# A change to a kernel

A Trainium2 kernel in raw Bass for eight cores. Each change is traced through the code before it is run; then its result is given, and at the end why.

## The inputs

From the reference program:

~~~python
kernel_name = 'mk_macaron_d1_jaxref_1024_e9ab5f'
~~~

The reference program's inputs, by name, type and shape, before any split over the cores:

~~~text
L0_attn_x: float32 [4, 4096, 1024]
L0_attn_A_log: float32 [128]
L0_attn_B_w: float32 [128, 1024]
L0_attn_B_b: float32 [128]
L0_attn_C_w: float32 [1024, 128]
L0_attn_C_b: float32 [1024]
L0_attn_norm_g: float32 [1024]
L0_attn_norm_b: float32 [1024]
L0_attn_ff1_w: float32 [512, 1536]
L0_attn_ff1_b: float32 [512]
L0_attn_ff2_w: float32 [512, 1536]
L0_attn_ff2_b: float32 [512]
L0_attn_ta_w: float32 [512, 1536]
L0_attn_ta_b: float32 [512]
L0_attn_tb_w: float32 [512, 1536]
L0_attn_tb_b: float32 [512]
L0_attn_out_w: float32 [1024, 512]
L0_attn_out_b: float32 [1024]
L0_ffn_w1: float32 [4096, 1024]
L0_ffn_conv_w: float32 [4096, 1, 3]
L0_ffn_conv_b: float32 [4096]
L0_ffn_w2: float32 [1024, 4096]
~~~

## The kernel

This version passes the check below. Parts that the changes do not touch are left out, as marked.

~~~python
import numpy as np
import concourse.bass as bass
import concourse.mybir as mybir
from concourse.bass_utils import run_bass_kernel_spmd
F32 = mybir.dt.float32
BF16 = mybir.dt.bfloat16
FP16 = mybir.dt.float16
FP8 = mybir.dt.float8e4
I32 = mybir.dt.int32
U8 = mybir.dt.uint8
AF = mybir.ActivationFunctionType
ALU = mybir.AluOpType
AX = mybir.AxisListType
ds = bass.ds
P = 128
S = 4096
D = 1024
DC = 8
HD = 4096
HC = 32
NS = 128
H = 512
KC = 4
LN_EPS = 1e-05
MAGIC = 1.5 * 2.0 ** 23
QOFF = 1536.0
LN1E8 = 18.420680743952367
XROWS = 2304
WLEN = 2176
YR = 48
T = 256
NG1, NG2 = 18, 17
NT1, NT2 = 9, 8
CN = 228
CL = 9
CW = 17
SJC = 230
ROUND_SLOT = {16: 0, 18: 1, 23: 2, 24: 3, 27: 4, 28: 5, 30: 6, 31: 7}
class Rows:
    def __init__(self, sp, i):
        self.group = sp.alloc_register()
        self.res = sp.alloc_register()
        sp.reg_mov(self.group, i * (4 * XROWS * D))
        sp.reg_mov(self.res, i * (4 * XROWS * D) + 4 * D)
        top = (2 * XROWS - P) * D * 4
        self.group_at = bass.RuntimeValue.of_register_unchecked(self.group, min_val=0, max_val=top)
        self.res_at = bass.RuntimeValue.of_register_unchecked(self.res, min_val=0, max_val=top)
def build_nc():
    nc = bass.Bass('TRN2', target_bir_lowering=False)
    dve, act, pe, pool, sp = nc.vector, nc.scalar, nc.tensor, nc.gpsimd, nc.sync
    def ext(name, shape, dt=F32):
        return nc.dram_tensor(name, shape, dt, kind='ExternalInput').ap()
    xall = ext('xall', [2 * XROWS * D])
    xbytes = xall.tensor.bitcast(U8)
# ... lines 55 to 69 left out
    obr = ext('obr', [1, D])
    ident = ext('ident', [P, P])
    pcore = ext('pcore', [P, 8])
    basebuf = nc.dram_tensor('basebuf', [XROWS, D], F32, kind='Internal').ap()
    x2buf = nc.dram_tensor('x2buf', [WLEN, D], F32, kind='Internal').ap()
    out = nc.dram_tensor('out', [2048, D], F32, kind='ExternalOutput').ap()
    size = {F32: 4, BF16: 2, FP16: 2, FP8: 1, I32: 4}
    top = [0]
    def at(name, offset, shape, dt=F32):
        n = size[dt]
        for k in shape[1:]:
            n *= k
        top[0] = max(top[0], offset + n)
        return nc.alloc_sbuf_tensor_at(name, shape, dt, offset=offset)
    O = 16512
# ... lines 85 to 88 left out
    RAW = O
    YB = O
    y = at('y', O, [P, YR, T])
    O += YR * T * 4
    QB = O
    q = at('q', O, [P, 3, HC, P], FP16)
    O += 3 * HC * P * 2
    XQT = O
# ... lines 97 to 100 left out
    xg = []
# ... lines 102 to 104 left out
    xqb = at('xqb', O, [P, D], BF16)
    O += D * 2
    x1t = []
# ... lines 108 to 110 left out
    MB = O
    M = at('M', O, [P, 4, T])
# ... lines 113 to 119 left out
    E = O
# ... lines 121 to 128 left out
    hC = at('hC', E, [P, KC, CN * CL], BF16)
    ow = at('ow', E + 16640, [P, KC, D], BF16)
    obhl = at('obhl', E + 24832, [P, D], BF16)
    Wp = at('Wp', E + 27200, [P, 1536], BF16)
    ab_ = {1: at('ab1', E + 23104, [P, 4, T]), 2: at('ab2', E + 26880, [P, 4, T])}
    O = E + 26880 + 4096
    raw = [at('raw0', W2Q + 16384, [P, HD])]
    for i in range(7):
        raw.append(at(f'raw{i + 1}', RAW + i * 16384, [P, HD]))
    Wh = at('Wh', YB, [P, KC, 1536], BF16)
    tbS1 = at('tbS1', YB + 12288, [P, 2, H])
    taS = at('taS', XQT, [P, KC, H])
    tbS0 = at('tbS0', XQT + 8192, [P, 2, H])
    wt = at('wt', YB + 16384, [P, WLEN])
    st_ = at('states', YB + 16384 + 8704, [P, WLEN + 4])
    sJ = at('sJ', YB + 16384 + 8704 + 8736, [P, CL, SJC], BF16)
    GB = YB + 16384 + 8704 + 8736 + 4160
    gate = [[at(f'gate{i}{j}', GB + (3 * j + i) * 928, [P, CN]) for j in range(2)] for i in range(3)]
    mixd = [at(f'mixd{j}', GB + 5568 + j * 928, [P, CN]) for j in range(2)]
    mixu = [at(f'mixu{j}', GB + 5568 + 1856 + j * 928, [P, CN]) for j in range(2)]
    assert GB + 5568 + 3712 <= YB + YR * T * 4
    hcur = [at(f'hcur{j}', MB + j * 1824, [P, KC, CN], BF16) for j in range(2)]
    def small(name, cols, dt=F32):
        nonlocal O
        t = at(name, O, [P, cols], dt)
        O += (cols * size[dt] + 31) // 32 * 32
        return t
    negc = small('negc', P, FP16)
    sel = small('sel', P, BF16)
# ... lines 158 to 176 left out
    cmag = small('cmag', 1)
    qoff = small('qoff', 1)
    chalf = small('chalf', 2)
# ... lines 180 to 183 left out
    m2h = small('m2h', 1)
    amx = small('amx', 2)
    ysc = small('ysc', 2)
    yrr = small('yrr', 2)
    scol = small('scol', 6)
    pbn = small('pbn', 12)
    pmv = small('pmv', 4)
    pco = small('pco', 4)
    ptm = small('ptm', 2)
    pam = small('pam', 1)
    psc = small('psc', 4)
    mbn = small('mbn', 12)
    mmv = small('mmv', 4)
    mve = small('mve', 2)
    mtm = small('mtm', 2)
    mrk = small('mrk', 4)
    mnm = small('mnm', 4)
# ... lines 201 to 205 left out
    bank = [nc.alloc_psum_tensor(f'bank{i}', [P, 512], F32) for i in range(8)]
    pA = bank[0:4]
    pB = bank[4:6]
    pT = bank[6]
    pM = bank[7]
    pTb = pT[:].bitcast(BF16)
    sem = nc.alloc_semaphore
# ... lines 213 to 233 left out
    pstat_part = sem('pstat_part')
    pstat_done = sem('pstat_done')
    pcoef_part = sem('pcoef_part')
    pcoef_done = sem('pcoef_done')
    xc_done = sem('xc_done')
    pamax_done = sem('pamax_done')
    pax = sem('pax')
    rnd_done = sem('rnd_done')
    xq_done = sem('xq_done')
    pT_done = sem('pT_done')
# ... lines 244 to 255 left out
    wp_done = sem('wp_done')
    op_done = sem('op_done')
    opadd_done = sem('opadd_done')
    xg_in = [sem('xg_in0'), sem('xg_in1')]
    xr_in = [sem('xr_in0'), sem('xr_in1')]
    st_out = [sem('st_out0'), sem('st_out1')]
    x2_out = [sem('x2_out0'), sem('x2_out1')]
    wx_in = sem('wx_in')
    whx_in = sem('whx_in')
    whta_in = sem('whta_in')
    whtb_in = [sem('whtb_in0'), sem('whtb_in1')]
    iota_done = sem('iota_done')
    exp_done = sem('exp_done')
    ssm = sem('ssm')
# ... lines 270 to 294 left out
    ob_in = sem('ob_in')
    ob_split = sem('ob_split')
    SMALL = 7
    SHIFT = -MAGIC
# ... lines 299 to 316 left out
    def weights_pool():
        pool.dma_start(CwT[:], Cwi.rearrange('(c p) n -> p c n', p=P)).then_inc(cw_in, 16)
    def weights_pe():
        pe.wait_ge(setup, 1)
        pe.transpose(pM[:, 0:P], lnb[:], idf[:]).then_inc(setup_pe, 1)
        pe.wait_ge(wmean, 1)
        pe.matmul(pM[:, 0:1], ones[:], tot[:], start=True, stop=True).then_inc(wmean_mm, 1)
        pe.wait_ge(bw_in, 16)
        pe.wait_ge(small_in, 16 * SMALL)
# ... lines 326 to 330 left out
        pe.wait_ge(setup, 3)
        pe.matmul(pM[:, 0:1], ones[:], tot[:], start=True, stop=True).then_inc(wmean_mm, 1)
    def weights_act():
        act.wait_ge(early_in, 48)
        act.activation(acol[:], lna[:], AF.Sigmoid).then_inc(setup_act, 1)
        act.wait_ge(setup_act, 1)
        act.activation(lna[:], acol[:], AF.Ln).then_inc(setup_act, 1)
        for c in range(16):
            act.wait_ge(wmean, 4 if c < 8 else 8)
            act.activation(raw[c % 8][:], raw[c % 8][:], AF.Identity, bias=cmag[:], scale=rw[:, c // 8:c // 8 + 1]).then_inc(wscaled, 1)
    def weights_dve():
        dve.memset(negc[:], -QOFF)
# ... lines 343 to 355 left out
        dve.wait_ge(setup_pe, 1)
        dve.tensor_reduce(lnmx[:], pM[:, 0:P], AX.X, ALU.max).then_inc(need_part, 1)
        dve.wait_ge(need_part, 1)
        dve.tensor_scalar(need[:], lnmx[:], 1921.0, -104.0, ALU.mult, ALU.is_gt).then_inc(need_part, 1)
# ... lines 360 to 364 left out
        for w in range(2):
            for c in range(8):
                dve.wait_ge(w_in[c], 16 * (w + 1))
                dve.tensor_reduce(asum[:, c:c + 1], raw[c][:], AX.X, ALU.add, apply_absolute_value=True).then_inc(absum, 1)
            dve.wait_ge(absum, 8 * (w + 1))
            dve.tensor_reduce(tot[:], asum[:], AX.X, ALU.add).then_inc(wmean, 1)
            dve.wait_ge(wmean_mm, w + 1)
            dve.tensor_scalar(mw[:, w:w + 1], pM[:, 0:1], 1.0 / (HD * D), 1e-05, ALU.mult, ALU.max).then_inc(wmean, 1)
            dve.wait_ge(wmean, 4 * w + 2)
            dve.reciprocal(rw[:, w:w + 1], mw[:, w:w + 1]).then_inc(wmean, 1)
            if w == 0:
                dve.wait_ge(small_in, 16 * SMALL)
                dve.tensor_scalar(convws[:], convws[:], mw[:, 0:1], None, ALU.mult).then_inc(wmean, 1)
                dve.tensor_copy(cbb[:], cbs[:])
                dve.wait_ge(bw_in, 16)
                for c in range(DC):
                    dve.tensor_scalar(Bwp[:, c, :], bwt32[:, c, :], gcol[:, c:c + 1], None, ALU.mult)
                dve.wait_ge(setup_pe, 2)
                dve.tensor_tensor(bbc[:], pM[:, 0:1], bbs[:], ALU.add).then_inc(setup, 1)
            else:
                dve.tensor_scalar(m2h[:], mw[:, 1:2], 0.5, None, ALU.mult).then_inc(wmean, 1)
            for c in range(8):
                n = 8 * w + c + 1
                dve.wait_ge(wscaled, n)
                dve.tensor_scalar(raw[c][:], raw[c][:], MAGIC + 1.0, MAGIC - 1.0, ALU.min, ALU.max).then_inc(wclip, 1)
                dve.wait_ge(wclip, n)
                if w == 0:
                    dve.tensor_scalar(w1q[:, c, :], raw[c][:], SHIFT, None, ALU.add, saturate=False).then_inc(wq_done, 1)
                else:
                    dve.tensor_scalar(w2q[:, 4 * c:4 * c + 4, :], raw[c][:].rearrange('p (k d) -> p k d', k=4), SHIFT, None,
                                      ALU.add, saturate=False).then_inc(wq_done, 1)
    NT = {1: NT1, 2: NT2}
    NG = {1: NG1, 2: NG2}
    def width(ph, j):
        return 128 if ph == 1 and j == 8 else T
    def halves(ph, t):
        return width(ph, t) // P
    def rows(ph, g):
        return 2 if ph == 2 and g == 16 else P
    def yslots(n, w):
        s0 = n % YR
        return y[:, s0:s0 + 4, 0:w]
    def x_load(ph, xw, g):
        if not 0 <= g < NG[ph]:
            return
        if g >= 2:
            sp.wait_ge(xq_done, g - 1)
        if ph == 1:
            sp.dma_start(xg[g % 2][:].bitcast(U8), bass.AP(xbytes, xw.group_at, [[4 * D, P], [1, 4 * D]])).then_inc(xg_in[g % 2], 16)
            sp.reg_add(xw.group, xw.group, 4 * P * D)
        else:
            n = rows(2, g)
            sp.dma_start(xg[g % 2][0:n, :], basebuf[126 + P * g:126 + P * g + n, :]).then_inc(xg_in[g % 2], 16)
    def x2_store(g):
        n = rows(2, g)
        sp.wait_ge(opadd_done, 2 * g + 2)
        sp.dma_start(x2buf[P * g:P * g + n, :], xg[g % 2][0:n, :]).then_inc(x2_out[g % 2], 16)
    def res_load(ph, xw, m):
        if m >= 2:
            sp.wait_ge(st_out[m % 2], 16 * (m // 2))
        if ph == 1:
            sp.dma_start(x1t[m % 2][:].bitcast(U8), bass.AP(xbytes, xw.res_at, [[4 * D, P], [1, 4 * D]])).then_inc(xr_in[m % 2], 16)
            sp.reg_add(xw.res, xw.res, 4 * P * D)
        else:
            sp.wait_ge(x2_out[m % 2], 16 * (m // 2 + 1))
            sp.wait_ge(x2_out[(m + 1) % 2], 16 * ((m + 1) // 2 + 1))
            sp.dma_start(x1t[m % 2][:], x2buf[P * m + 1:P * m + 1 + P, :]).then_inc(xr_in[m % 2], 16)
    def row_store(ph, m):
        if ph == 1:
            sp.wait_ge(base_done, m + 1)
            sp.dma_start(basebuf[P * m:P * m + P, :], x1t[m % 2][:]).then_inc(st_out[m % 2], 16)
        else:
            sp.wait_ge(evac_done, 2 * m + 2)
            sp.dma_start(out[P * m:P * m + P, :], x1t[m % 2][:]).then_inc(st_out[m % 2], 16)
    def ffn_sp(ph, xw):
        nt, ng = NT[ph], NG[ph]
        nm = 17 if ph == 1 else 16
        for gg in (0, 2):
            x_load(ph, xw, gg)
            x_load(ph, xw, gg + 1)
            if ph == 2:
                x2_store(gg)
                x2_store(gg + 1)
        x_load(ph, xw, 4)
        for j in range(nt + 3):
            if 0 <= 2 * (j - 3) + 1 < nm and j >= 3:
                row_store(ph, 2 * (j - 3) + 1)
            if 0 <= 2 * (j - 2) + 1 < nm and j >= 2:
                res_load(ph, xw, 2 * (j - 2) + 1)
            x_load(ph, xw, 2 * j + 5)
            if ph == 2 and 2 * j + 4 < ng:
                x2_store(2 * j + 4)
            if j >= 2 and 2 * (j - 2) < nm:
                row_store(ph, 2 * (j - 2))
            x_load(ph, xw, 2 * j + 6)
            if ph == 2 and 2 * j + 5 < ng:
                x2_store(2 * j + 5)
            if j >= 1 and 2 * (j - 1) < nm:
                res_load(ph, xw, 2 * (j - 1))
        sp.wait_ge(st_out[0], 16 * ((nm + 1) // 2))
        sp.wait_ge(st_out[1], 16 * (nm // 2))
    def ffn_pe(ph):
        nt, ng = NT[ph], NG[ph]
        n_p = n_m = 0
        pm_sem, pm_val = None, 0
        def turn_x(g):
            nonlocal n_p
            n = rows(ph, g)
            pe.wait_ge(xq_done, g + 1)
            if n_p:
                pe.wait_ge(xqT_done, n_p)
            if n_m:
                pe.wait_ge(xnT_done, n_m)
            for c in range(DC):
                tr = pe.transpose(pTb[:, c * P:c * P + n], xqb[0:n, c * P:(c + 1) * P], idb[0:n, 0:n])
            tr.then_inc(pT_done, 1)
            n_p += 1
        def turn_xn(m):
            nonlocal n_m
            pe.wait_ge(xn_done, m + 1)
            if n_p:
                pe.wait_ge(xqT_done, n_p)
            if n_m:
                pe.wait_ge(xnT_done, n_m)
            for c in range(DC):
                tr = pe.transpose(pTb[:, c * P:(c + 1) * P], xn[:, c * P:(c + 1) * P], idb[:])
            tr.then_inc(mT_done, 1)
            n_m += 1
        def project_b(m):
            nonlocal pm_sem, pm_val
            pe.wait_ge(xnT_done, m + 1)
            if pm_val:
                pe.wait_ge(pm_sem, pm_val)
            for c in range(DC):
                mm = pe.matmul(pM[:, 0:P], Bwp[:, c, :], xnT[:, c, :], start=c == 0, stop=c == DC - 1)
            mm.then_inc(bproj_done, 1)
            pm_sem, pm_val = bsb_done, m + 1
        def project_out(g, h):
            nonlocal pm_sem, pm_val
            n = rows(2, g)
            if g == 0 and h == 0:
                pe.wait_ge(hc_done, CL)
                pe.wait_ge(ow_in, 16)
                pe.wait_ge(ob_split, 4)
            if pm_val:
                pe.wait_ge(pm_sem, pm_val)
            for b in range(KC):
                pe.matmul(pM[0:n, :], hC[:, b, P * g:P * g + n], ow[:, b, 512 * h:512 * h + 512], start=b == 0, stop=False)
            pe.matmul(pM[0:n, :], sel[:, 0:n], obhl[:, 512 * h:512 * h + 512], start=False, stop=True).then_inc(op_done, 1)
            pm_sem, pm_val = opadd_done, 2 * g + h + 1
        for gg in (0, 2):
            if ph == 2:
                project_out(gg, 0)
                project_out(gg, 1)
                project_out(gg + 1, 0)
                project_out(gg + 1, 1)
            turn_x(gg)
            turn_x(gg + 1)
        for j in range(nt + 2):
            tw = width(ph, j)
            t = j - 2
            for k in range(HC):
                if j < nt:
                    n = HC * j + k
# ... lines 529 to 542 left out
                if 0 <= t and i < 2 * halves(ph, t):
# ... lines 544 to 555 left out
                    if k % 8 == 7:
                        pe.matmul(pB[e % 2][:], negc[:], S2[:, 512 * h:512 * h + 512], start=False, stop=True).then_inc(b_done, 1)
                if ph == 2 and k == 1 and 2 * j + 4 < ng:
                    project_out(2 * j + 4, 0)
# ... lines 560 to 563 left out
                if k == 8 and 1 <= j <= nt:
                    pe.wait_ge(fold_done, j)
                    if pm_val:
                        pe.wait_ge(pm_sem, pm_val)
                    for g in range(halves(ph, j - 1)):
                        tr = pe.transpose(pM[:, g * P:(g + 1) * P], rep[:, g, :], idf[:])
# ... lines 570 to 586 left out
                if k == 23 and ph == 1 and 1 <= j <= 8:
# ... lines 588 to 590 left out
                    if pm_val:
                        pe.wait_ge(pm_sem, pm_val)
                    for c in range(DC):
                        pe.matmul(pM[:, 0:256], CwT[:, c, :], wtmp[:, c, :], start=c == 0, stop=c == DC - 1)
# ... lines 595 to 603 left out
                    project_b(2 * (j - 2))
    def ffn_act(ph):
        nt, ng = NT[ph], NG[ph]
        def round_x(g):
            act.wait_ge(pamax_done, g + 1)
            n = rows(ph, g)
            act.activation(xg[g % 2][0:n, :], xg[g % 2][0:n, :], AF.Identity, bias=cmag[0:n, :],
                           scale=psc[0:n, 2 * (g % 2) + 1:2 * (g % 2) + 2]).then_inc(rnd_done, 1)
        def place_x(g):
            act.wait_ge(pT_done, g + 1)
            n = rows(ph, g)
            src = pTb.rearrange('p (c t) -> p c t', t=P)
            t, c0 = g // 2, P * (g % 2)
            if g % 2 == 1:
                act.activation(xqT[t % 3][:, :, c0:c0 + n], src[:, :, 0:n], AF.Identity).then_inc(xqT_done, 1)
            else:
                if t < nt:
                    act.activation(xqT[t % 3][:, :, c0:c0 + n], src[:, :, 0:n], AF.Identity)
                if t >= 1:
                    w = width(ph, t - 1)
                    ev = act.activation(xqT[(t - 1) % 3][:, :, w:w + 2], src[:, :, 0:2], AF.Identity)
                    ev.then_inc(xqT_done, 1)
                else:
                    act.activation(xqT[2][:, 0:1, 0:2], src[:, 0:1, 0:2], AF.Identity).then_inc(xqT_done, 1)
        def silu(t, b):
            act.wait_ge(conv_done, HC * t + 4 * b + 4)
            v = yslots(HC * t + 4 * b, width(ph, t))
            act.activation(v, v, AF.Silu).then_inc(silu_done, 1)
        def absolute(t, b):
            act.wait_ge(silu_done, 8 * t + b + 1)
            if b == 0:
                if t:
                    act.wait_ge(fold_done, t)
            else:
                if 7 * t + b - 1:
                    act.wait_ge(max_done, 7 * t + b - 1)
            w = width(ph, t)
            dst = ab_[ph] if b else M
            act.activation(dst[:, :, 0:w], yslots(HC * t + 4 * b, w), AF.Abs).then_inc(abs_done, 1)
        def round_y(t, b):
            act.wait_ge(scaled_done, 8 * t + b + 1)
            if t >= 1:
                act.wait_ge(b_done, 4 * (t - 1) + 2)
            w = width(ph, t)
            src = yslots(HC * t + 4 * b, w).rearrange('p k (g t) -> p k g t', t=P)
            step = 1 + t % 2
            dst = q[:, 0:(w // P - 1) * step + 1:step, 4 * b:4 * b + 4, :].rearrange('p g k t -> p k g t')
            act.activation(dst, src, AF.Identity, bias=qoff[:]).then_inc(round_done, 1)
        def place_xn(m):
            act.wait_ge(mT_done, m + 1)
            if m >= 1:
                act.wait_ge(bproj_done, m)
            act.activation(xnT[:].rearrange('p c t -> p (c t)'), pTb, AF.Identity).then_inc(xnT_done, 1)
        def keep_b(m):
            act.wait_ge(bproj_done, m + 1)
            act.activation(Bsb[:, P * m:P * m + P], pM[:, 0:P], AF.Identity, bias=bbc[:]).then_inc(bsb_done, 1)
        for gg in (0, 2):
            round_x(gg)
            round_x(gg + 1)
            place_x(gg)
            place_x(gg + 1)
        for j in range(nt + 3):
            tw = width(ph, j)
            for k in range(HC):
                if k in ROUND_SLOT and 1 <= j <= nt:
                    round_y(j - 1, ROUND_SLOT[k])
                if j < nt:
# ... lines 671 to 674 left out
                    act.activation(y[:, n % YR, 0:tw], pA[n % 4][:, 1:tw + 1], AF.Identity, bias=convbs[:, k:k + 1],
                                   scale=convws[:, 3 * k + 1:3 * k + 2]).then_inc(tap_done, 1)
                if k == 1 and ph == 1 and j == 1:
                    for h in range(2):
                        act.wait_ge(s2_mm, 1)
                        act.activation(S2[:, 512 * h:512 * h + 512], pB[h][:], AF.Identity).then_inc(s2_done, 1)
                if k == 1 and ph == 1 and j >= 3 and 2 * (j - 3) < 17:
                    keep_b(2 * (j - 3))
# ... lines 683 to 694 left out
                if k == 13 and 1 <= j <= nt:
# ... lines 696 to 698 left out
                    w = width(ph, j - 1)
                    act.activation(Rb[:, 0:w], pM[:, 0:w], AF.Identity).then_inc(rb_done, 1)
                if k == 15 and 2 * j + 4 < ng:
                    round_x(2 * j + 4)
# ... lines 703 to 710 left out
    def ffn_dve(ph):
        nt, ng = NT[ph], NG[ph]
        n_st = n_pa = n_ms = n_yc = 0
        def add_out(g, h):
            n = rows(2, g)
            dve.wait_ge(op_done, 2 * g + h + 1)
            if h == 0:
                dve.wait_ge(xg_in[g % 2], 16 * (g // 2 + 1))
            v = xg[g % 2][0:n, 512 * h:512 * h + 512]
            dve.tensor_tensor(v, pM[0:n, :], v, ALU.add).then_inc(opadd_done, 1)
        def stat_x(g):
            nonlocal n_st
            n = rows(ph, g)
            if ph == 1:
                dve.wait_ge(xg_in[g % 2], 16 * (g // 2 + 1))
            else:
                dve.wait_ge(opadd_done, 2 * g + 2)
            if g >= 2:
                dve.wait_ge(pcoef_done, g - 1)
            if g:
                dve.wait_ge(pstat_done, g)
            dve.bn_stats(pbn[0:n, 0:6], xg[g % 2][0:n, 0:512])
            dve.bn_stats(pbn[0:n, 6:12], xg[g % 2][0:n, 512:1024]).then_inc(pstat_part, 1)
            n_st += 1
            dve.wait_ge(pstat_part, n_st)
            dve.bn_aggr(pmv[0:n, 2 * (g % 2):2 * (g % 2) + 2], pbn[0:n, :]).then_inc(pstat_done, 1)
        def amax_x(g):
            nonlocal n_pa
            n = rows(ph, g)
            a = 2 * (g % 2)
            dve.wait_ge(xc_done, g + 1)
            if g >= 2:
                dve.wait_ge(xq_done, g - 1)
            dve.tensor_reduce(pam[0:n, :], xg[g % 2][0:n, :], AX.X, ALU.max, apply_absolute_value=True).then_inc(pax, 1)
            n_pa += 1
            dve.wait_ge(pax, n_pa)
            dve.tensor_scalar(psc[0:n, a:a + 1], pam[0:n, :], 1e-05, 1.0 / 127.0, ALU.max, ALU.mult).then_inc(pax, 1)
            n_pa += 1
            dve.wait_ge(pax, n_pa)
            if ph == 2 and g in (0, 16):
                dve.reciprocal(psc[0:n, a + 1:a + 2], psc[0:n, a:a + 1]).then_inc(pax, 1)
                n_pa += 1
                dve.wait_ge(pax, n_pa)
                col = 2 if g == 0 else 3
                dve.tensor_tensor(psc[0:n, a:a + 1], psc[0:n, a:a + 1], pcs[0:n, col:col + 1], ALU.mult).then_inc(pamax_done, 1)
            else:
                dve.reciprocal(psc[0:n, a + 1:a + 2], psc[0:n, a:a + 1]).then_inc(pamax_done, 1)
        def take_max(t, b):
            dve.wait_ge(abs_done, 8 * t + b + 1)
            if b >= 2:
                dve.wait_ge(max_done, 7 * t + b - 1)
            w = width(ph, t)
            dve.tensor_tensor(M[:, :, 0:w], M[:, :, 0:w], ab_[ph][:, :, 0:w], ALU.max).then_inc(max_done, 1)
        def fold(t):
            w = width(ph, t)
            dve.wait_ge(max_done, 7 * t + 7)
            dve.tensor_tensor(M[:, 0:2, 0:w], M[:, 0:2, 0:w], M[:, 2:4, 0:w], ALU.max).then_inc(fold_half, 1)
            dve.wait_ge(fold_half, t + 1)
            if t:
                dve.wait_ge(repT_done, t)
            dve.tensor_tensor(rep[:].rearrange('p g t -> p (g t)')[:, 0:w], M[:, 0, 0:w], M[:, 1, 0:w], ALU.max).then_inc(fold_done, 1)
        def y_scale(t):
            nonlocal n_yc
# ... lines 774 to 776 left out
            if t:
                dve.wait_ge(rep_done, t)
            dve.tensor_reduce(amx[:, 0:ng_], pM[:, 0:ng_ * P].rearrange('p (g t) -> p g t', t=P), AX.X, ALU.max).then_inc(ychain, 1)
            n_yc += 1
            dve.wait_ge(ychain, n_yc)
            dve.tensor_scalar(ysc[:, 0:ng_], amx[:, 0:ng_], 1e-05, 1.0 / 127.0, ALU.max, ALU.mult).then_inc(ychain, 1)
            n_yc += 1
            dve.wait_ge(ychain, n_yc)
# ... lines 785 to 789 left out
        def evacuate(t, i):
            e = 4 * t + i
            g, h = i // 2, i % 2
            m = 2 * t + g
            dve.wait_ge(b_done, e + 1)
            dve.wait_ge(rep_done, t + 1)
            if h == 0:
                dve.wait_ge(xr_in[m % 2], 16 * (m // 2 + 1))
            v = x1t[m % 2][:, 512 * h:512 * h + 512]
            dve.scalar_tensor_tensor(v, pB[e % 2][:], scol[:, 2 * (t % 3) + g:2 * (t % 3) + g + 1], v, ALU.mult, ALU.add).then_inc(evac_done, 1)
        def stat_out(m, h):
            nonlocal n_ms
            dve.wait_ge(evac_done, 2 * m + h + 1)
            if m:
                dve.wait_ge(mstat_done, m)
            dve.bn_stats(mbn[:, 6 * h:6 * h + 6], x1t[m % 2][:, 512 * h:512 * h + 512]).then_inc(mstat_part, 1)
            n_ms += 1
            if h == 1:
                dve.wait_ge(mstat_part, n_ms)
                if m >= 2:
                    dve.wait_ge(mcoef_done, m - 1)
                dve.bn_aggr(mmv[:, 2 * (m % 2):2 * (m % 2) + 2], mbn[:]).then_inc(mstat_done, 1)
        def tap2(j, k):
            n = HC * j + k
            w = width(ph, j)
            v = y[:, n % YR, 0:w]
            dve.wait_ge(conv1_done, n + 1)
            dve.scalar_tensor_tensor(v, pA[n % 4][:, 2:w + 2], convws[:, 3 * k + 2:3 * k + 3], v, ALU.mult, ALU.add).then_inc(conv_done, 1)
        def fold_weights(p):
            dve.wait_ge(wfold_done, p + 1)
            dve.tensor_tensor(bcr[:, 2 * p:2 * p + 2], pM[:, 256:258], gbs[:, 2 * p:2 * p + 2], ALU.add)
            if p < 4:
                dve.tensor_copy(Wp[:, 256 * p:256 * p + 256], pM[:, 0:256]).then_inc(wp_done, 1)
            elif p < 6:
                dve.tensor_scalar(wta[:, 256 * (p - 4):256 * (p - 3)], pM[:, 0:256], 0.1, None, ALU.mult).then_inc(wp_done, 1)
            else:
                dve.wait_ge(wp_done, p - 1)
                dve.tensor_tensor(Wp[:, 1024 + 256 * (p - 6):1024 + 256 * (p - 5)], pM[:, 0:256], wta[:, 256 * (p - 6):256 * (p - 5)],
                                  ALU.add).then_inc(wp_done, 1)
        for gg in (0, 2):
            for g in (gg, gg + 1):
                if ph == 2:
                    add_out(g, 0)
                    add_out(g, 1)
                stat_x(g)
            amax_x(gg)
            amax_x(gg + 1)
        for j in range(nt + 3):
            tw = width(ph, j)
            t = j - 2
            for k in range(HC):
                if j < nt:
                    n = HC * j + k
                    v = y[:, n % YR, 0:tw]
                    dve.wait_ge(tap_done, n + 1)
                    dve.scalar_tensor_tensor(v, pA[n % 4][:, 0:tw], convws[:, 3 * k:3 * k + 1], v, ALU.mult, ALU.add).then_inc(conv1_done, 1)
                    if k:
                        tap2(j, k - 1)
# ... lines 848 to 887 left out
                    stat_out(2 * t + 1, 0)
                if k == 27 and 2 * j + 5 < ng:
                    amax_x(2 * j + 5)
    def ffn_pool(ph):
        nt, ng = NT[ph], NG[ph]
        n_pc = n_mc = 0
        def coef_x(g):
            nonlocal n_pc
            n = rows(ph, g)
            a = 2 * (g % 2)
            ve, tm, rs = ptm[0:n, 0:1], ptm[0:n, 1:2], pco[0:n, a:a + 1]
            pool.wait_ge(pstat_done, g + 1)
            if g >= 2:
                pool.wait_ge(xc_done, g - 1)
            pool.tensor_scalar(ve, pmv[0:n, a + 1:a + 2], LN_EPS, None, ALU.add).then_inc(pcoef_part, 1)
            pool.wait_ge(pcoef_part, n_pc + 1)
            pool.tensor_tensor(rs, ve, chalf[0:n, 0:1], ALU.pow).then_inc(pcoef_part, 1)
            pool.wait_ge(pcoef_part, n_pc + 2)
            pool.tensor_tensor(tm, rs, rs, ALU.mult).then_inc(pcoef_part, 1)
            pool.wait_ge(pcoef_part, n_pc + 3)
            pool.tensor_tensor(tm, tm, ve, ALU.mult).then_inc(pcoef_part, 1)
            pool.wait_ge(pcoef_part, n_pc + 4)
            pool.tensor_scalar(tm, tm, -0.5, 1.5, ALU.mult, ALU.add).then_inc(pcoef_part, 1)
            pool.wait_ge(pcoef_part, n_pc + 5)
            pool.tensor_tensor(rs, rs, tm, ALU.mult).then_inc(pcoef_part, 1)
            pool.wait_ge(pcoef_part, n_pc + 6)
            pool.tensor_scalar(pco[0:n, a + 1:a + 2], pmv[0:n, a:a + 1], rs, -1.0, ALU.mult, ALU.mult).then_inc(pcoef_done, 1)
            n_pc += 6
        def center(g):
            n = rows(ph, g)
            a = 2 * (g % 2)
            pool.wait_ge(pcoef_done, g + 1)
            if ph == 2:
                pool.wait_ge(x2_out[g % 2], 16 * (g // 2 + 1))
            pool.tensor_scalar(xg[g % 2][0:n, :], xg[g % 2][0:n, :], pco[0:n, a:a + 1], pco[0:n, a + 1:a + 2],
                               ALU.mult, ALU.add).then_inc(xc_done, 1)
        def norm_out(m):
            a = 2 * (m % 2)
            pool.wait_ge(mcoef_done, m + 1)
            if m >= 1:
                pool.wait_ge(mT_done, m)
            pool.tensor_scalar(xn[:], x1t[m % 2][:], mrk[:, a + 1:a + 2], mnm[:, a + 1:a + 2], ALU.mult, ALU.add).then_inc(xn_done, 1)
        def base_out(m):
            a = 2 * (m % 2)
            pool.wait_ge(xn_done, m + 1)
            pool.tensor_scalar(x1t[m % 2][:], x1t[m % 2][:], mop[:, m % 2:m % 2 + 1], mnm[:, a:a + 1], ALU.mult, ALU.add).then_inc(base_done, 1)
        def quant_x(g):
            n = rows(ph, g)
            a = 2 * (g % 2)
            pool.wait_ge(rnd_done, g + 1)
            if g >= 1:
                pool.wait_ge(pT_done, g)
            pool.tensor_scalar(xqb[0:n, :], xg[g % 2][0:n, :], SHIFT, psc[0:n, a:a + 1], ALU.add, ALU.mult).then_inc(xq_done, 1)
        def coef_out(m):
            nonlocal n_mc
            a = 2 * (m % 2)
            mean, var = mmv[:, a:a + 1], mmv[:, a + 1:a + 2]
            rk = mrk[:, a:a + 2]
            pool.wait_ge(mstat_done, m + 1)
            if m >= 2:
                pool.wait_ge(base_done, m - 1)
            pool.tensor_scalar(mve[:, 0:1], var, LN_EPS, None, ALU.add)
            pool.tensor_scalar(mve[:, 1:2], var, 1.0 + LN_EPS, LN_EPS * LN_EPS, ALU.mult, ALU.add).then_inc(mcoef_part, 1)
            pool.wait_ge(mcoef_part, n_mc + 1)
            pool.tensor_tensor(rk, mve[:], chalf[:], ALU.pow).then_inc(mcoef_part, 1)
            pool.wait_ge(mcoef_part, n_mc + 2)
            pool.tensor_tensor(mtm[:], rk, rk, ALU.mult).then_inc(mcoef_part, 1)
            pool.wait_ge(mcoef_part, n_mc + 3)
            pool.tensor_tensor(mtm[:], mtm[:], mve[:], ALU.mult).then_inc(mcoef_part, 1)
            pool.wait_ge(mcoef_part, n_mc + 4)
            pool.tensor_scalar(mtm[:], mtm[:], -0.5, 1.5, ALU.mult, ALU.add).then_inc(mcoef_part, 1)
            pool.wait_ge(mcoef_part, n_mc + 5)
            pool.tensor_tensor(rk, rk, mtm[:], ALU.mult).then_inc(mcoef_part, 1)
            pool.wait_ge(mcoef_part, n_mc + 6)
            pool.tensor_scalar(mop[:, m % 2:m % 2 + 1], mrk[:, a:a + 1], 1.0, None, ALU.add)
            pool.tensor_scalar(mnm[:, a:a + 2], rk, mean, -1.0, ALU.mult, ALU.mult).then_inc(mcoef_done, 1)
            n_mc += 6
        def scale_y(t, b):
            w = width(ph, t)
            if b == 0:
                pool.wait_ge(rb_done, t + 1)
            v = yslots(HC * t + 4 * b, w)
            pool.tensor_tensor(v, v, Rb[:, 0:w].unsqueeze(1).to_broadcast([P, 4, w]), ALU.mult).then_inc(scaled_done, 1)
        if ph == 1:
            pool.wait_ge(setup, 3)
            pool.dma_start(wtmp[:], Wx4[:, 0:256].rearrange('(c p) m -> p c m', p=P)).then_inc(wx_in, 16)
        for gg in (0, 2):
            coef_x(gg)
            center(gg)
            coef_x(gg + 1)
            center(gg + 1)
            quant_x(gg)
            quant_x(gg + 1)
        for j in range(nt + 2):
            t = j - 1
            if ph == 1 and 2 <= j <= 8:
                pool.wait_ge(wfold_done, j - 1)
                pool.dma_start(wtmp[:], Wx4[:, 256 * (j - 1):256 * j].rearrange('(c p) m -> p c m', p=P)).then_inc(wx_in, 16)
            if ph == 1 and j == nt:
# ... lines 987 to 1019 left out
    def ssm_pool():
        pool.wait_ge(round_done, 8 * NT1)
        pool.iota(wt[:], [[1, WLEN]], channel_multiplier=0, allow_small_or_imprecise_dtypes=True).then_inc(iota_done, 1)
        pool.wait_ge(cw_in, 16)
        pool.wait_ge(wx_in, 128)
        pool.wait_ge(whx_in, 16)
        pool.wait_ge(whta_in, 16)
        pool.wait_ge(whtb_in[0], 16)
        pool.wait_ge(whtb_in[1], 16)
        pool.dma_reset(range(wx_in.num, whtb_in[1].num + 1))
    def ssm_act():
        act.wait_ge(ssm, 3)
        act.activation(wt[:], wt[:], AF.Exp).then_inc(exp_done, 1)
# ... lines 1033 to 1056 left out
        dve.tensor_scalar(tofs[:], tofs[:], 2048.0, None, ALU.add)
        dve.tensor_copy(sJ[:], st_[:, 108:108 + CL * SJC].rearrange('p (c k) -> p k c', k=CL))
        dve.wait_ge(whx_in, 16)
    NSTEP = CW + CL
    def cfc_pool():
        pool.dma_start(ow[:], owT.rearrange('(k p) d -> p k d', p=P)).then_inc(ow_in, 16)
        pool.dma_start(x1t[0][0:1, :], obr).then_inc(ob_in, 16)
        pool.dma_start(x1t[0][32:33, :], obr).then_inc(ob_in, 16)
        hv = hC[:].rearrange('p b (c k) -> p b c k', k=CL)
        for s in range(CW, NSTEP):
            pool.wait_ge(h_done, 4 * s + 4)
            pool.tensor_copy(hv[:, :, :, s - CW], hcur[s % 2][:]).then_inc(hc_done, 1)
    def cfc_pe():
        for s in range(NSTEP):
# ... lines 1071 to 1073 left out
            def cols(i):
                c0 = 512 * (i % 3) + P * (i // 3)
                return slice(c0, c0 + P)
# ... lines 1077 to 1100 left out
    def cfc_act():
        for s in range(NSTEP):
            for i in range(12):
                n = 12 * s + i
                b, f = i // 3, i % 3
                act.wait_ge(gate_mm, n + 1)
                if n >= 6:
                    act.wait_ge(h_done, (n - 6) // 3 + 1)
                act.activation(gate[f][b % 2][:], bank[n % 8][:, 0:CN], AF.Tanh, bias=bcr[:, 4 * f + b:4 * f + b + 1],
                               scale=0.5 if f == 2 else 1.0).then_inc(gate_done, 1)
    def cfc_dve():
        for s in range(NSTEP):
            for b in range(4):
# ... lines 1114 to 1116 left out
                dve.wait_ge(gate_done, 3 * n + 2)
                dve.tensor_tensor(mixd[b % 2][:], f2[:], f1[:], ALU.subtract).then_inc(mix_d, 1)
                dve.wait_ge(gate_done, 3 * n + 3)
                dve.wait_ge(mix_d, n + 1)
# ... lines 1121 to 1124 left out
                if s in (CW - CL, CW):
                    c = 1 if s == CW - CL else 0
                    dve.scalar_tensor_tensor(hh, mixu[b % 2][:], 0.5, f1[:], ALU.mult, ALU.add).then_inc(mix_h, 1)
                    dve.wait_ge(mix_h, b + 1 + (4 if s == CW else 0))
                    dve.tensor_tensor(hh[:, c:c + 1], hh[:, c:c + 1], pcs[:, 4:5], ALU.mult).then_inc(h_done, 1)
                else:
                    dve.scalar_tensor_tensor(hh, mixu[b % 2][:], 0.5, f1[:], ALU.mult, ALU.add).then_inc(h_done, 1)
    def bias_dve():
        ob32 = x1t[0]
        dve.memset(obhl[:], 0.0).then_inc(ob_split, 1)
        dve.wait_ge(ob_split, 1)
        dve.wait_ge(ob_in, 32)
        dve.tensor_copy(obhl[0:1, :], ob32[0:1, :])
        dve.tensor_copy(obhl[32:33, :], ob32[32:33, :]).then_inc(ob_split, 1)
        dve.wait_ge(ob_split, 2)
        dve.tensor_tensor(ob32[32:33, :], ob32[32:33, :], obhl[32:33, :], ALU.subtract).then_inc(ob_split, 1)
        dve.wait_ge(ob_split, 3)
        dve.tensor_copy(obhl[32:33, :], ob32[32:33, :]).then_inc(ob_split, 1)
    weights_sp()
    weights_pool()
# ... lines 1145 to 1173 left out
    def arr(name):
        return np.asarray(inputs[name], f32)
# ... lines 1176 to 1179 left out
    def cols(v, n):
        return np.ascontiguousarray(v.reshape(n, P).T)
# ... lines 1182 to 1219 left out
def kernel(**inputs):
    in_maps = _prep_inputs(inputs)
    nc = build_nc()
    res = run_bass_kernel_spmd(nc, in_maps, core_ids=list(range(8)))
    full = np.empty((4, S, D), np.float32)
    for c in range(8):
        b, hf = c // 2, c % 2
        full[b, 2048 * hf:2048 * (hf + 1), :] = np.asarray(res.results[c]['out'])
    return full
~~~

## The check

Each version is built for the chip and then run in the instruction-level simulator with its race detector on. The run must end, and the outputs must be finite and agree with the reference within bounds. A version can fail by a data race, a semaphore race, a deadlock, NaN or inf, wrong values, a read of memory that it has not written, or a refusal by the build. The simulator fills memory that was never written with NaN and refuses most reads of bytes that still belong to an earlier tile.

## Change 1, to the kernel above

~~~diff
--- before.py
+++ after.py
@@ -187,11 +187,11 @@
     yrr = small('yrr', 2)
     scol = small('scol', 6)
     pbn = small('pbn', 12)
-    pmv = small('pmv', 4)
-    pco = small('pco', 4)
-    ptm = small('ptm', 2)
+    pmv = small('pmv', 8)
+    pco = small('pco', 8)
+    ptm = small('ptm', 4)
     pam = small('pam', 1)
-    psc = small('psc', 4)
+    psc = small('psc', 8)
     mbn = small('mbn', 12)
     mmv = small('mmv', 4)
     mve = small('mve', 2)
@@ -260,6 +260,8 @@
     xr_in = [sem('xr_in0'), sem('xr_in1')]
     st_out = [sem('st_out0'), sem('st_out1')]
     x2_out = [sem('x2_out0'), sem('x2_out1')]
+    xh_in = [sem('xh_in0'), sem('xh_in1')]
+    xh_out = [sem('xh_out0'), sem('xh_out1')]
     wx_in = sem('wx_in')
     whx_in = sem('whx_in')
     whta_in = sem('whta_in')
@@ -401,33 +403,45 @@
         return width(ph, t) // P
     def rows(ph, g):
         return 2 if ph == 2 and g == 16 else P
+    def xbuf(g):
+        return x1t[g - 2] if g in (2, 3) else xg[g % 2]
+    def x_in(g):
+        return xh_in[g - 2] if g in (2, 3) else xg_in[g % 2]
+    def x2_stored(g):
+        return xh_out[g - 2] if g in (2, 3) else x2_out[g % 2]
+    def x_turn(g):
+        return 1 if g < 4 else g // 2
     def yslots(n, w):
         s0 = n % YR
         return y[:, s0:s0 + 4, 0:w]
+    def out_bank(g, h):
+        return (pA + pB + [pM, pT])[2 * g + h] if g < 4 else pM
     def x_load(ph, xw, g):
         if not 0 <= g < NG[ph]:
             return
-        if g >= 2:
-            sp.wait_ge(xq_done, g - 1)
+        if g >= 4:
+            sp.wait_ge(xq_done, g - 3 if g < 6 else g - 1)
         if ph == 1:
-            sp.dma_start(xg[g % 2][:].bitcast(U8), bass.AP(xbytes, xw.group_at, [[4 * D, P], [1, 4 * D]])).then_inc(xg_in[g % 2], 16)
+            sp.dma_start(xbuf(g)[:].bitcast(U8), bass.AP(xbytes, xw.group_at, [[4 * D, P], [1, 4 * D]])).then_inc(x_in(g), 16)
             sp.reg_add(xw.group, xw.group, 4 * P * D)
         else:
             n = rows(2, g)
-            sp.dma_start(xg[g % 2][0:n, :], basebuf[126 + P * g:126 + P * g + n, :]).then_inc(xg_in[g % 2], 16)
+            sp.dma_start(xbuf(g)[0:n, :], basebuf[126 + P * g:126 + P * g + n, :]).then_inc(x_in(g), 16)
     def x2_store(g):
         n = rows(2, g)
         sp.wait_ge(opadd_done, 2 * g + 2)
-        sp.dma_start(x2buf[P * g:P * g + n, :], xg[g % 2][0:n, :]).then_inc(x2_out[g % 2], 16)
+        sp.dma_start(x2buf[P * g:P * g + n, :], xbuf(g)[0:n, :]).then_inc(x2_stored(g), 16)
     def res_load(ph, xw, m):
         if m >= 2:
             sp.wait_ge(st_out[m % 2], 16 * (m // 2))
+        else:
+            sp.wait_ge(xq_done, m + 3)
         if ph == 1:
             sp.dma_start(x1t[m % 2][:].bitcast(U8), bass.AP(xbytes, xw.res_at, [[4 * D, P], [1, 4 * D]])).then_inc(xr_in[m % 2], 16)
             sp.reg_add(xw.res, xw.res, 4 * P * D)
         else:
-            sp.wait_ge(x2_out[m % 2], 16 * (m // 2 + 1))
-            sp.wait_ge(x2_out[(m + 1) % 2], 16 * ((m + 1) // 2 + 1))
+            sp.wait_ge(x2_stored(m), 16 * x_turn(m))
+            sp.wait_ge(x2_stored(m + 1), 16 * x_turn(m + 1))
             sp.dma_start(x1t[m % 2][:], x2buf[P * m + 1:P * m + 1 + P, :]).then_inc(xr_in[m % 2], 16)
     def row_store(ph, m):
         if ph == 1:
@@ -439,12 +453,11 @@
     def ffn_sp(ph, xw):
         nt, ng = NT[ph], NG[ph]
         nm = 17 if ph == 1 else 16
-        for gg in (0, 2):
-            x_load(ph, xw, gg)
-            x_load(ph, xw, gg + 1)
-            if ph == 2:
-                x2_store(gg)
-                x2_store(gg + 1)
+        for g in range(4):
+            x_load(ph, xw, g)
+        if ph == 2:
+            for g in range(4):
+                x2_store(g)
         x_load(ph, xw, 4)
         for j in range(nt + 3):
             if 0 <= 2 * (j - 3) + 1 < nm and j >= 3:
@@ -506,20 +519,21 @@
                 pe.wait_ge(hc_done, CL)
                 pe.wait_ge(ow_in, 16)
                 pe.wait_ge(ob_split, 4)
-            if pm_val:
+            if g >= 4 and pm_val:
                 pe.wait_ge(pm_sem, pm_val)
+            dst = out_bank(g, h)
             for b in range(KC):
-                pe.matmul(pM[0:n, :], hC[:, b, P * g:P * g + n], ow[:, b, 512 * h:512 * h + 512], start=b == 0, stop=False)
-            pe.matmul(pM[0:n, :], sel[:, 0:n], obhl[:, 512 * h:512 * h + 512], start=False, stop=True).then_inc(op_done, 1)
-            pm_sem, pm_val = opadd_done, 2 * g + h + 1
-        for gg in (0, 2):
-            if ph == 2:
-                project_out(gg, 0)
-                project_out(gg, 1)
-                project_out(gg + 1, 0)
-                project_out(gg + 1, 1)
-            turn_x(gg)
-            turn_x(gg + 1)
+                pe.matmul(dst[0:n, :], hC[:, b, P * g:P * g + n], ow[:, b, 512 * h:512 * h + 512], start=b == 0, stop=False)
+            pe.matmul(dst[0:n, :], sel[:, 0:n], obhl[:, 512 * h:512 * h + 512], start=False, stop=True).then_inc(op_done, 1)
+            if dst is pM:
+                pm_sem, pm_val = opadd_done, 2 * g + h + 1
+        if ph == 2:
+            for g in range(4):
+                project_out(g, 0)
+                project_out(g, 1)
+            pe.wait_ge(opadd_done, 8)
+        for g in range(4):
+            turn_x(g)
         for j in range(nt + 2):
             tw = width(ph, j)
             t = j - 2
@@ -607,8 +621,8 @@
         def round_x(g):
             act.wait_ge(pamax_done, g + 1)
             n = rows(ph, g)
-            act.activation(xg[g % 2][0:n, :], xg[g % 2][0:n, :], AF.Identity, bias=cmag[0:n, :],
-                           scale=psc[0:n, 2 * (g % 2) + 1:2 * (g % 2) + 2]).then_inc(rnd_done, 1)
+            a = 2 * (g % 4)
+            act.activation(xbuf(g)[0:n, :], xbuf(g)[0:n, :], AF.Identity, bias=cmag[0:n, :], scale=psc[0:n, a + 1:a + 2]).then_inc(rnd_done, 1)
         def place_x(g):
             act.wait_ge(pT_done, g + 1)
             n = rows(ph, g)
@@ -657,11 +671,14 @@
         def keep_b(m):
             act.wait_ge(bproj_done, m + 1)
             act.activation(Bsb[:, P * m:P * m + P], pM[:, 0:P], AF.Identity, bias=bbc[:]).then_inc(bsb_done, 1)
-        for gg in (0, 2):
-            round_x(gg)
-            round_x(gg + 1)
-            place_x(gg)
-            place_x(gg + 1)
+        round_x(0)
+        round_x(1)
+        place_x(0)
+        place_x(1)
+        round_x(2)
+        place_x(2)
+        round_x(3)
+        place_x(3)
         for j in range(nt + 3):
             tw = width(ph, j)
             for k in range(HC):
@@ -715,33 +732,33 @@
             n = rows(2, g)
             dve.wait_ge(op_done, 2 * g + h + 1)
             if h == 0:
-                dve.wait_ge(xg_in[g % 2], 16 * (g // 2 + 1))
-            v = xg[g % 2][0:n, 512 * h:512 * h + 512]
-            dve.tensor_tensor(v, pM[0:n, :], v, ALU.add).then_inc(opadd_done, 1)
+                dve.wait_ge(x_in(g), 16 * x_turn(g))
+            v = xbuf(g)[0:n, 512 * h:512 * h + 512]
+            dve.tensor_tensor(v, out_bank(g, h)[0:n, :], v, ALU.add).then_inc(opadd_done, 1)
         def stat_x(g):
             nonlocal n_st
             n = rows(ph, g)
             if ph == 1:
-                dve.wait_ge(xg_in[g % 2], 16 * (g // 2 + 1))
+                dve.wait_ge(x_in(g), 16 * x_turn(g))
             else:
                 dve.wait_ge(opadd_done, 2 * g + 2)
-            if g >= 2:
-                dve.wait_ge(pcoef_done, g - 1)
+            if g >= 4:
+                dve.wait_ge(xc_done, g - 3)
             if g:
                 dve.wait_ge(pstat_done, g)
-            dve.bn_stats(pbn[0:n, 0:6], xg[g % 2][0:n, 0:512])
-            dve.bn_stats(pbn[0:n, 6:12], xg[g % 2][0:n, 512:1024]).then_inc(pstat_part, 1)
+            dve.bn_stats(pbn[0:n, 0:6], xbuf(g)[0:n, 0:512])
+            dve.bn_stats(pbn[0:n, 6:12], xbuf(g)[0:n, 512:1024]).then_inc(pstat_part, 1)
             n_st += 1
             dve.wait_ge(pstat_part, n_st)
-            dve.bn_aggr(pmv[0:n, 2 * (g % 2):2 * (g % 2) + 2], pbn[0:n, :]).then_inc(pstat_done, 1)
+            dve.bn_aggr(pmv[0:n, 2 * (g % 4):2 * (g % 4) + 2], pbn[0:n, :]).then_inc(pstat_done, 1)
         def amax_x(g):
             nonlocal n_pa
             n = rows(ph, g)
-            a = 2 * (g % 2)
+            a = 2 * (g % 4)
             dve.wait_ge(xc_done, g + 1)
-            if g >= 2:
-                dve.wait_ge(xq_done, g - 1)
-            dve.tensor_reduce(pam[0:n, :], xg[g % 2][0:n, :], AX.X, ALU.max, apply_absolute_value=True).then_inc(pax, 1)
+            if g >= 4:
+                dve.wait_ge(xq_done, g - 3)
+            dve.tensor_reduce(pam[0:n, :], xbuf(g)[0:n, :], AX.X, ALU.max, apply_absolute_value=True).then_inc(pax, 1)
             n_pa += 1
             dve.wait_ge(pax, n_pa)
             dve.tensor_scalar(psc[0:n, a:a + 1], pam[0:n, :], 1e-05, 1.0 / 127.0, ALU.max, ALU.mult).then_inc(pax, 1)
@@ -826,14 +843,24 @@
                 dve.wait_ge(wp_done, p - 1)
                 dve.tensor_tensor(Wp[:, 1024 + 256 * (p - 6):1024 + 256 * (p - 5)], pM[:, 0:256], wta[:, 256 * (p - 6):256 * (p - 5)],
                                   ALU.add).then_inc(wp_done, 1)
-        for gg in (0, 2):
-            for g in (gg, gg + 1):
-                if ph == 2:
-                    add_out(g, 0)
-                    add_out(g, 1)
-                stat_x(g)
-            amax_x(gg)
-            amax_x(gg + 1)
+        def quant_head(g):
+            dve.wait_ge(rnd_done, g + 1)
+            if g:
+                dve.wait_ge(pT_done, g)
+            dve.tensor_scalar(xqb[:], xbuf(g)[:], SHIFT, psc[:, 2 * g:2 * g + 1], ALU.add, ALU.mult).then_inc(xq_done, 1)
+        for g in range(4):
+            if ph == 2:
+                add_out(g, 0)
+                add_out(g, 1)
+            stat_x(g)
+        amax_x(0)
+        amax_x(1)
+        quant_head(0)
+        quant_head(1)
+        amax_x(2)
+        quant_head(2)
+        amax_x(3)
+        quant_head(3)
         for j in range(nt + 3):
             tw = width(ph, j)
             t = j - 2
@@ -891,17 +918,18 @@
     def ffn_pool(ph):
         nt, ng = NT[ph], NG[ph]
         n_pc = n_mc = 0
-        def coef_x(g):
+        def coef_x(g, c=1):
             nonlocal n_pc
             n = rows(ph, g)
-            a = 2 * (g % 2)
-            ve, tm, rs = ptm[0:n, 0:1], ptm[0:n, 1:2], pco[0:n, a:a + 1]
-            pool.wait_ge(pstat_done, g + 1)
-            if g >= 2:
-                pool.wait_ge(xc_done, g - 1)
-            pool.tensor_scalar(ve, pmv[0:n, a + 1:a + 2], LN_EPS, None, ALU.add).then_inc(pcoef_part, 1)
+            a = 2 * (g % 4)
+            z = a + 2 * c
+            ve, tm, rs = ptm[0:n, 0:c], ptm[0:n, 2:2 + c], pco[0:n, a:z:2]
+            pool.wait_ge(pstat_done, g + c)
+            if g >= 4:
+                pool.wait_ge(xc_done, g - 3)
+            pool.tensor_scalar(ve, pmv[0:n, a + 1:z:2], LN_EPS, None, ALU.add).then_inc(pcoef_part, 1)
             pool.wait_ge(pcoef_part, n_pc + 1)
-            pool.tensor_tensor(rs, ve, chalf[0:n, 0:1], ALU.pow).then_inc(pcoef_part, 1)
+            pool.tensor_tensor(rs, ve, chalf[0:n, 0:c], ALU.pow).then_inc(pcoef_part, 1)
             pool.wait_ge(pcoef_part, n_pc + 2)
             pool.tensor_tensor(tm, rs, rs, ALU.mult).then_inc(pcoef_part, 1)
             pool.wait_ge(pcoef_part, n_pc + 3)
@@ -909,18 +937,16 @@
             pool.wait_ge(pcoef_part, n_pc + 4)
             pool.tensor_scalar(tm, tm, -0.5, 1.5, ALU.mult, ALU.add).then_inc(pcoef_part, 1)
             pool.wait_ge(pcoef_part, n_pc + 5)
-            pool.tensor_tensor(rs, rs, tm, ALU.mult).then_inc(pcoef_part, 1)
-            pool.wait_ge(pcoef_part, n_pc + 6)
-            pool.tensor_scalar(pco[0:n, a + 1:a + 2], pmv[0:n, a:a + 1], rs, -1.0, ALU.mult, ALU.mult).then_inc(pcoef_done, 1)
-            n_pc += 6
+            pool.tensor_tensor(rs, rs, tm, ALU.mult).then_inc(pcoef_done, c)
+            n_pc += 5
         def center(g):
             n = rows(ph, g)
-            a = 2 * (g % 2)
+            a = 2 * (g % 4)
             pool.wait_ge(pcoef_done, g + 1)
             if ph == 2:
-                pool.wait_ge(x2_out[g % 2], 16 * (g // 2 + 1))
-            pool.tensor_scalar(xg[g % 2][0:n, :], xg[g % 2][0:n, :], pco[0:n, a:a + 1], pco[0:n, a + 1:a + 2],
-                               ALU.mult, ALU.add).then_inc(xc_done, 1)
+                pool.wait_ge(x2_stored(g), 16 * x_turn(g))
+            pool.tensor_scalar(xbuf(g)[0:n, :], xbuf(g)[0:n, :], pmv[0:n, a:a + 1], pco[0:n, a:a + 1],
+                               ALU.subtract, ALU.mult).then_inc(xc_done, 1)
         def norm_out(m):
             a = 2 * (m % 2)
             pool.wait_ge(mcoef_done, m + 1)
@@ -933,11 +959,11 @@
             pool.tensor_scalar(x1t[m % 2][:], x1t[m % 2][:], mop[:, m % 2:m % 2 + 1], mnm[:, a:a + 1], ALU.mult, ALU.add).then_inc(base_done, 1)
         def quant_x(g):
             n = rows(ph, g)
-            a = 2 * (g % 2)
+            a = 2 * (g % 4)
             pool.wait_ge(rnd_done, g + 1)
             if g >= 1:
                 pool.wait_ge(pT_done, g)
-            pool.tensor_scalar(xqb[0:n, :], xg[g % 2][0:n, :], SHIFT, psc[0:n, a:a + 1], ALU.add, ALU.mult).then_inc(xq_done, 1)
+            pool.tensor_scalar(xqb[0:n, :], xbuf(g)[0:n, :], SHIFT, psc[0:n, a:a + 1], ALU.add, ALU.mult).then_inc(xq_done, 1)
         def coef_out(m):
             nonlocal n_mc
             a = 2 * (m % 2)
@@ -971,13 +997,10 @@
         if ph == 1:
             pool.wait_ge(setup, 3)
             pool.dma_start(wtmp[:], Wx4[:, 0:256].rearrange('(c p) m -> p c m', p=P)).then_inc(wx_in, 16)
-        for gg in (0, 2):
-            coef_x(gg)
-            center(gg)
-            coef_x(gg + 1)
-            center(gg + 1)
-            quant_x(gg)
-            quant_x(gg + 1)
+        for g in (0, 2):
+            coef_x(g, 2)
+            center(g)
+            center(g + 1)
         for j in range(nt + 2):
             t = j - 1
             if ph == 1 and 2 <= j <= 8:
~~~

### Trace

1. Hunks in order.
- `pmv`, `pco`, `psc` grow from 4 to 8 columns and `ptm` from 2 to 4. This is a few dozen bytes.
- New semaphores are `xh_in[2]` and `xh_out[2]`.
- Helpers `xbuf`, `x_in`, `x2_stored`, `x_turn` and `out_bank` send groups 2 and 3 to `x1t[0]` and `x1t[1]`. The first eight output projections go to banks pA, pB, pM, pT.
- `x_load` waits only from g = 4. `x2_store` and `res_load` follow the helpers, and `res_load` for m < 2 gains `xq_done >= m + 3`.
- `ffn_sp` loads four groups, then stores four.
- `project_out` and the PE head issue eight projections, then wait `opadd_done >= 8`, then run four turns.
- The ACT head is reordered, and `psc` is indexed by g % 4.
- On DVE, `stat_x` and `amax_x` have new waits, and the new `quant_head` writes `xqb`.
- On Pool, `coef_x(g, 2)` works on two columns, increments `pcoef_done` by c and drops the product column. `center` uses subtract then multiply. The head no longer quantizes.

2. Load counts. `xg_in[0]` gets g = 0 (16) and g = 4 (32), and `x_turn(4)` = 2 asks for 32. Group 2 raises `xh_in[0]` to 16 with turn 1. Group 16 is the eighth load on `xg_in[0]` (0, 4, 6, 8, 10, 12, 14, 16), so it reaches 128, and 16 * (16 // 2) = 128. The counts agree.

3. Reuse of xg. Load 4 overwrites group 0 after `xq_done >= 1`, load 5 after 2 (group 1), load 6 after 5 (group 4), and load 16 after 15 (group 14). Each wait names the last reader of its buffer.

4. Is x1t free when residuals arrive? `res_load(0)` waits `xq_done >= 3`, the quantization of group 2, and `res_load(1)` waits 4. In phase 2 they also wait `x2_stored(0)`, `(1)` and `(2)`. For m = 3 the `x2_stored` waits are `xh_out[1]` at 16 and `x2_out[0]` at 32 (group 4). The reuse at the residual end is ordered.

5. Can the head deadlock? DVE runs amax 0, amax 1, quant 0, quant 1. Quant 1 needs `rnd_done` 2 and `pT_done` 1, and turn 0 needs only `xq_done` 1. ACT has done round 0 and 1, then place 0 and 1. Turn 1 needs `xq_done` 2 and `xqT_done` 1. Then amax 2, round 2, quant 2 (`pT_done` 2), turn 2, place 2, round 3, quant 3. No cycle appears.

6. `xq_done` now has two incrementing engines. Pool's first increment, `quant_x(4)`, waits `pT_done >= 4`. Turn 3 waited `xq_done >= 4`, so all DVE increments come first. The semaphore is unambiguous.

7. Statistics. `stat_x(4)` overwrites pmv columns 0:2 after `xc_done >= 1`, when center 0 has read them. `coef_x(4)` waits the same value before touching `pco`. In `coef_x(0, 2)`, `pmv[:, 1:4:2]` gives columns 1 and 3, `pco[:, 0:4:2]` gives 0 and 2, and ptm gives 0:2 and 2:4, so the shapes match. For g = 2 the slices are 5:8:2 and 4:8:2. Five part increments match `n_pc += 5`. (x - mean) * rs equals the old affine form up to rounding. `chalf` column 1 already drives the same Newton step in `coef_out`. The ptm writes of the next call follow `center`'s wait on `pcoef_done`.

8. Is an increment of 2 on a compute instruction legal? The Trainium skill's overview states that compute semaphores increment by 1. Whether the builder refuses 2 does not show in the printed lines, so this stays a small open risk.

9. PSUM. Indices 0 to 7 map to eight distinct banks: g = 3, h = 0 is pM and h = 1 is pT. Each DVE add waits `op_done >= 2g + h + 1`, so PE fills another bank while one is read. `opadd_done >= 8` precedes the first transpose into pT and the conv matmuls into pA. The first projection waits `hc_done >= CL`. The last copy needed `h_done` 4 * 25 + 4 = 104, which every tanh read of the gate banks precedes. pM's next user waits `opadd_done >= 7`, the value for g = 3, h = 0. The banks hold up.

10. The first write to the newly borrowed memory is examined next. In phase 2 SP issues `x_load(2)` with `xbuf(2)` = `x1t[0]`: `sp.dma_start(xbuf(g)[0:n, :], basebuf[...]).then_inc(x_in(g), 16)`. Its only wait line is `if g >= 4`, so none applies. Who else holds `x1t[0]` around then? `cfc_pool` issues `pool.dma_start(x1t[0][0:1, :], obr)` and the same for row 32. `bias_dve` sets `ob32 = x1t[0]`, copies row 0, subtracts in place on row 32, then copies row 32 into `obhl`, ending at `ob_split` 4.

11. Does anything order these before load 2? The waits for `ob_split >= 4`, `ow_in` and `hc_done` sit on PE, inside `project_out`. Formerly the first phase-2 write to `x1t[0]` was `res_load(0)`, behind `x2_out`, hence `opadd_done`, `op_done` and `ob_split` 4. That chain covered the staging rows. The new load goes ahead of every projection, and SP waits on neither `ob_in` nor `ob_split`. In `ffn_sp`, the loads for g = 0 to 3 come first with no wait.

12. Could an earlier rendezvous cover it? The top-level calls are left out. The dma_reset at the end of `ssm_pool` marks where phase-1 semaphores appear to be retired, before cfc. No cfc function for SP is printed. The PE waits on `hc_done` and `ob_split` inside phase 2 would be needless if all engines met after cfc and `bias_dve`. The printed lines therefore leave SP free during cfc. DMAs from SP and Pool run on the same engines unordered, as the skill's DMA page says, so even the two writes to `x1t[0]` have no order.

13. Remaining place: phase 1's early load of x1t over the weight staging area `raw`. It depends on the left-out join after the weights, which xg already needed. Nothing is concluded.

14. Ranking. The first fault expected is the unordered phase-2 DMA into `x1t[0]` against the obr staging writes and `bias_dve`'s reads and in-place write. A detector that asks for ordering would report it before any wrong bias value. The increment of 2 and an unseen barrier after cfc are the uncertainties. The forecast is a data race.

Verdict before the run: it fails with a data race (chance of passing: 30 in 100).

### Result

The version failed with a data race.

~~~text
RaceCondition: Single-core race (core 0)
WRITE(x1t0_53) without proper synchronization with prior op WRITE(x1t0_53) that updates ob_in to 16, but this WRITE only waited on ob_in >= 0. Both are SDMA packets (numbered per (queue, engine) ring, over the whole run, in the order their producers registered them): prior is packets on SWDGE queue 0 (qPoolDynamic) engines 0,1,2,3,4,5,6,7,8,9,10,11,12,13,14,15 (#14 on engine 0); current is packets on HWDGE queue of SP (qSPDynamicHW) engines 0,1,2,3,4,5,6,7,8,9,10,11,12,13,14,15 (#81 on engine 0): different DMA queues, and nothing but a waited semaphore orders packets across queues. Remedy: wai [cut]
Prior Instruction I-9675 :  PL DMACopy out=[dt.float32@x1t0_53_set:[[1024, 1], [64, 16], [1, 64]]] in=[dt.float32@obr_set:[[64, 16], [1, 1], [1, 64]]] queue=qPoolDynamic mode=Copy oob_is_err=True cce_op=AluOpType.bypass single_packet=False ant_dge_precooked=False  update:S[ob_in]+=16
Current Instruction I-13324 :  SP DMACopy out=[dt.float32@x1t0_53_set:[[1024, 128], [1, 1024]]] in=[dt.float32@basebuf_set+391168:[[1024, 128], [1, 1024]]] queue=qSPDynamicHW mode=Copy oob_is_err=True cce_op=AluOpType.bypass single_packet=False ant_dge_precooked=True  update:S[xh_in0]+=16
~~~

## Trying a fix

Steps 10 and 11 found this: I-9675 is the `obr` write to `x1t[0]` raising `ob_in` to 16; I-13324 is phase 2's `x_load(2)`, updating `xh_in0`. SP must wait for `ob_split` 4, since `ob_in` alone would leave `bias_dve` unordered. The remedy text is cut.

~~~diff
--- before.py
+++ after.py
@@ -427,4 +427,6 @@
         else:
             n = rows(2, g)
+            if g == 2:
+                sp.wait_ge(ob_split, 4)
             sp.dma_start(xbuf(g)[0:n, :], basebuf[126 + P * g:126 + P * g + n, :]).then_inc(x_in(g), 16)
     def x2_store(g):
~~~

`ob_split` 4 follows both staging DMAs, through `ob_in` 32, and every `bias_dve` access to `x1t[0]`, so load 2 is ordered. `bias_dve` needs no phase-2 load, so no cycle shows. A hidden fault remains possible: the left-out code that restarts semaphores between phases may miss `xh_in` and `xh_out`, and `pcoef_done` rises by 2. These weigh more than the new wait. Chance of passing: 72 in 100.

The patched version passed the check.

The run confirms that a wait for `ob_split` 4 ahead of load 2 clears the check, and it was not run on a chip. The patch cures the fault. It gives up the overlap of loads 2 and 3 with `bias_dve`; load 3 is held only by SP's order, so issuing it before load 2 would be another form, which was not run. The forecast's doubt about how `xh_in` and `xh_out` restart was a guess at left-out lines, and no fault from it showed.

## Why change 1 failed

The deciding rule, from the message, is that only a waited semaphore orders packets of different DMA queues. The DMA page of the Trainium skill agrees that nothing orders DMAs across the 16 engines. Before the change, the chain behind `res_load(0)` in step 11 protected `x1t[0]`. On a chip, the staged bias could be lost or `obr` bytes could land in group 2's rows, depending on timing.

The trace in hindsight. The forecast was right, and steps 10 and 11 decided it. Step 12 reads too much into the `dma_reset`: its printed range runs from `wx_in` to `whtb_in[1]`, five weight-load semaphores, and does not show `xg_in`, `xr_in`, `st_out` or `x2_out` being retired.

Step 12 also inferred, without seeing the left-out top-level calls, that no meeting point holds SP until cfc and `bias_dve` are done; the message settles that for this pair of writes. Step 8's doubt about an increment of 2 and step 13's about `raw` are settled for the check alone, since the patched version keeps both.

To carry over. When a load is moved earlier by borrowing another buffer, list every other user of that buffer, one-off staging DMAs and aliases included, and check that the issuing engine itself waits, directly or through a chain, on their semaphores, or that a barrier which covers them comes before the load.
